# A change to a kernel

A Trainium2 kernel in raw Bass. Each change is traced through the code before it is run; then its result is given, and at the end why.

## The inputs

The reference program's inputs, by name, type and shape:

~~~text
x: float32 [16, 100, 256]
ctx_1024: float32 [16, 361, 256]
mask_Bx1x1xS2_ff1: float32 [16, 1, 1, 361]
L0_xattn_wq: float32 [256, 256]
L0_xattn_bq: float32 [256]
L0_xattn_wk: float32 [256, 256]
L0_xattn_bk: float32 [256]
L0_xattn_wv: float32 [256, 256]
L0_xattn_bv: float32 [256]
L0_xattn_wo: float32 [256, 256]
L0_xattn_bo: float32 [256]
L0_ffn_norm_g: float32 [256]
L0_ffn_norm_b: float32 [256]
L0_ffn_slot_g: float32 [256]
L0_ffn_slot_b: float32 [256]
L0_ffn_scale: float32 [1]
L0_ffn_slot_embeds: float32 [16, 64, 256]
L0_ffn_Wg: float32 [16, 256, 512]
L0_ffn_bg: float32 [16, 512]
L0_ffn_Wu: float32 [16, 256, 512]
L0_ffn_bu: float32 [16, 512]
L0_ffn_Wd: float32 [16, 512, 256]
L0_ffn_bd: float32 [16, 256]
~~~

## The kernel

This version passes the check below. Parts that the changes do not touch are left out, as marked.

~~~python
from contextlib import ExitStack
import concourse.bass as bass
from concourse import mybir
ALU = mybir.AluOpType
ACT = mybir.ActivationFunctionType
AX = mybir.AxisListType
F32 = mybir.dt.float32
F32R = mybir.dt.float32r
BF16 = mybir.dt.bfloat16
F16 = mybir.dt.float16
P = 128
BANK = 512
B, N, S, D = 16, 100, 361, 256
H = 16
HD = D // H
SCALE_INV = HD ** 0.5
# ... lines 17 to 42 stand in the diff
def kc_size(j):
    return KC if j < NKC - 1 else KLAST
def at(ap, b):
    v = ap[bass.ds(b, 1)]
    names = " ".join("abcd"[:len(v.shape) - 1])
    return v.rearrange(f"o {names} -> (o {names.split()[0]}) {' '.join(names.split()[1:])}")
def at_mid(t, b):
    return t[:, bass.ds(b, 1), :].rearrange("p o d -> p (o d)")
def v_part(t, r, j0, j1, kn):
    return t[0:kn, j0:j1, :, r * HD:(r + 1) * HD]
def v_heads(t, j0, j1, kn):
    return t[0:kn, j0:j1, :].rearrange("p j (h d) -> p j h d", d=HD)
def v_ps_heads(t, kn):
    return t[0:kn].rearrange("p j (h d) -> p j h d", d=HD)
SC = E * SL // P
SG = SC // 2
BH = B // 2
# ... lines 60 to 72 left out
def attention_phase(nc, ctx, a, keep):
    x, ctxT, mask = a["x"], a["ctxT"], a["mask"]
    x1_all, x_all = keep["x1"], keep["xn"]
    ident = keep["ident"]
    def sb(name, shape, dt):
# ... lines 78 to 115 stand in the diff
    slot_st, slot_mv, slot_rs = sb("slot_st", [P, SC, 6], F32), sb("slot_mv", [P, SC, 2], F32), sb("slot_rs", [P, SC], F32)
    slot_ve = sb("slot_ve", [P, SC], F32)
# ... lines 118 to 141 stand in the diff
            step(t, t, 0)
        trips = (B - 7) // NBUF
        with eng.Fori(0, trips) as trip:
            for i in range(NBUF):
                step(NBUF * trip + 3 + i, 3 + i, trip)
        for t in range(NBUF * trips + 3, B + 2):
# ... lines 148 to 155 stand in the diff
        else:
# ... lines 157 to 167 stand in the diff
    def _(sp):
        def load_w(n):
            sp.dma_start(w[n][:], a["w" + n].rearrange("(c p) n -> p c n", p=P)).then_inc(w_in[n], 16)
        def load_ctx(n, par, done=ctx_in[2]):
            sp.dma_start(cx[par][:], at(ctxT, n).rearrange("(c p) k -> p c k", p=P)).then_inc(done, 16)
# ... lines 173 to 175 left out
        load_ctx(1, 1, ctx_in[1])
        load_ctx(2, 2)
# ... lines 178 to 184 stand in the diff
            if maxima:
# ... lines 186 to 225 stand in the diff
            if keys:
                pool.wait_ge(ln_mv, p + 1)
                if t >= -2:
                    pool.wait_ge(xl_ready, p)
                pool.sem_inc(waited, 1)
# ... lines 231 to 268 stand in the diff
                pool.wait_ge(slot_gain, 2)
                nc.gpsimd.tensor_tensor(slot[:], slot[:], gain, ALU.mult).then_inc(slot_scaled, 1)
            if t == B - 2:
                pool.wait_ge(slot_scaled, 1)
                nc.gpsimd.tensor_tensor(slot[:], slot[:], bias, ALU.add).then_inc(slot_ready, 1)
        steps(pool, step)
    @block.vector
# ... lines 276 to 291 stand in the diff
            nc.vector.tensor_scalar(slot_b[:], slot_b[:], scale[:], None, ALU.mult).then_inc(slot_gain, 1)
            for j in range(SC):
                nc.vector.bn_stats(slot_st[:, j, :], slot[:, j, :]).then_inc(slot_stats, 1)
# ... lines 295 to 298 left out
            dve.wait_ge(slot_rstd, 1)
            for j in range(SC):
                nc.vector.tensor_scalar(slot[:, j, :], slot[:, j, :], slot_mv[:, j, 0:1], slot_rs[:, j:j + 1], ALU.subtract, ALU.mult).then_inc(slot_norm, 1)
# ... lines 302 to 312 stand in the diff
                dve.wait_ge(v_hi, 2 * n + g + 1)
                if t >= -1:
# ... lines 315 to 323 stand in the diff
            if s == AT["ln"] and keys:
                dve.wait_ge(x_in[0 if t < 1 else 1], 16)
                if t >= -2:
                    dve.wait_ge(ln_rstd, p)
                nc.vector.bn_stats(stats[:], at_mid(x_all, p)).then_inc(ln_stats, 1)
# ... lines 329 to 331 left out
            if s == AT["xl"] and keys:
                dve.wait_ge(ln_rstd, p + 1)
# ... lines 334 to 379 stand in the diff
        def step(b, t, trip):
# ... lines 381 to 386 stand in the diff
    @block.scalar
# ... lines 388 to 411 stand in the diff
                act.wait_ge(v_done, 2 * n + g + 1)
                if t >= 1:
                    act.wait_ge(pv_done, NHALF * b)
                nc.scalar.activation(v_part(v3[(t + 2) % NBUF], 0, j0, j1, kn), v_ps_heads(v_ps[g], kn), ACT.Copy).then_inc(v_hi, 1)
            def value_mid(g):
                j0, j1 = V_GROUPS[g]
# ... lines 418 to 456 stand in the diff
                    act.wait_ge(y_done, b - 1)
                nc.scalar.activation(attT[:], attT_ps, ACT.Copy).then_inc(attT_ready, 1)
            if values:
                for g in range(2):
                    if s == AT["v_hi"][g]:
                        value_hi(g)
                    if s == AT["v_mid"][g]:
                        value_mid(g)
        def step(b, t, trip):
            for s in range(SLOTS):
                part(s + SLOTS, b - 1, t - 1, trip)
                part(s, b, t, trip)
# ... lines 469 to 506 stand in the diff
                if i == 0:
                    pe.wait_ge(v_lo, 2 * b + 2)
                    pe.wait_ge(v_mid, 2 * b + 2)
                    if t >= 1:
                        pe.wait_ge(osum_ready, 2 * b)
# ... lines 512 to 518 stand in the diff
                                              skip_group_check=True)
                mm.then_inc(pv_done, 1)
            def keys_proj(c):
                if c == 0:
                    if t == -3:
                        pe.wait_ge(w_in["k"], 16)
                    if t < -1:
                        pe.wait_ge(ctx_in[t + 3], 16)
                    else:
# ... lines 528 to 534 stand in the diff
                for kc in range(2):
                    mm = nc.tensor.matmul(k_ps[c], w["k"][:, kc, c * P:(c + 1) * P], cx_p[:, kc, :], start=(kc == 0), stop=(kc == 1))
                mm.then_inc(k_done, 1)
            def values_proj(j):
                g = 0 if j < V_GROUPS[0][1] else 1
                kn = kc_size(j)
# ... lines 541 to 567 stand in the diff
                if s == AT["q"]:
                    if t == -3:
                        pe.wait_ge(w_in["q"], 16)
                    pe.wait_ge(xlT_ready, p + 1)
                    for c in range(2):
                        for kc in range(2):
                            mm = nc.tensor.matmul(q_ps[:, c, :], w["q"][:, kc, c * P:(c + 1) * P], xlT[:, kc, :], start=(kc == 0), stop=(kc == 1))
                    mm.then_inc(q_done, 1)
            if out:
                if s == AT["attT"]:
                    pe.wait_ge(att_ready, b)
                    if values:
                        pe.wait_ge(v_hi, 2 * n + 2)
                        pe.wait_ge(v_res, 2 * n + 2)
                    else:
                        pe.wait_ge(x1_ready, b - 1)
                    for c in range(2):
# ... lines 585 to 592 stand in the diff
                    mm.then_inc(y_done, 1)
            for j in range(NKC):
                if values and s == AT["v"][j]:
# ... lines 596 to 609 stand in the diff
                for g in range(SC // 2):
                    if g >= 2:
# ... lines 612 to 618 stand in the diff
    x1_all, xn_all, ident, neg_half, seT = keep["x1"], keep["xn"], keep["ident"], keep["neg_half"], keep["seT"]
    norm_g, norm_b = keep["norm_g"], keep["norm_b"]
    combine_dram, dispatch_dram = keep["combine_dram"], keep["dispatch_dram"]
    def sb(name, shape, dt):
        return ctx.enter_context(nc.sbuf_tensor(name, shape, dt))
    def sem(name):
        return ctx.enter_context(nc.semaphore(name))
    def psum(name, shape):
        return ctx.enter_context(nc.psum_tensor(name, shape, F32))
    bank_x = psum("rt_x", [P, BANK])
    logits = psum("rt_logits", [P, 2, BANK])
    lT_ps = psum("rt_lT", [P, 2, BANK])
    out_ps = psum("rt_out", [P, 2, BANK])
# ... lines 632 to 634 left out
    y1, y2, y3, xn = (sb(f"rt_{n}", [N, D], F32) for n in ("y1", "y2", "y3", "xn"))
# ... lines 636 to 641 left out
    l1_stats, l1_mv, l1_ve, l1_rs, l1_ready = (sem("l1_" + n) for n in ("stats", "mv", "ve", "rs", "ready"))
    l2_stats, l2_mv, l2_ve, l2_rs, l2_n, l2_g, xn_ready = (sem("l2_" + n) for n in ("stats", "mv", "ve", "rs", "n", "g", "ready"))
    xn_kept, xnT_done, xnT_ready, logits_done = sem("xn_kept"), sem("xnT_done"), sem("xnT_ready"), sem("logits_done")
    tokmax_ready, ecomb_ready, lcopy_ready, rz_ready = (sem(n) for n in ("tokmax_ready", "ecomb_ready", "lcopy_ready", "rz_ready"))
    lT_done, slotmax_ready, edisp_ready, rzs_ready, dispn_ready = (
        sem(n) for n in ("lT_done", "slotmax_ready", "edisp_ready", "rzs_ready", "dispn_ready"))
# ... lines 648 to 661 left out
    def _(sp):
        def step(b, t):
            weights, exps, logit, norm = stages(t)
# ... lines 665 to 675 left out
    def _(pool):
        def step(b, t):
            weights, exps, logit, norm = stages(t)
# ... lines 679 to 709 left out
    def _(dve):
        def part(s, b, t):
            weights, exps, logit, norm = stages(t)
# ... lines 713 to 770 left out
    def _(act):
        def part(s, b, t):
            weights, exps, logit, norm = stages(t)
# ... lines 774 to 788 left out
            for g in range(2):
# ... lines 790 to 795 left out
                if exps and s == AT_RT["e_disp"][g]:
                    act.wait_ge(slotmax_ready, 2 * b + g + 1)
                    for j in range(SG * g, SG * g + SG):
# ... lines 799 to 801 left out
                        nc.scalar.activation(e_disp[:, j, :], lT_ps[:, g, (j % SG) * N:(j % SG) * N + N], ACT.Exp,
                                             bias=neg_max_s[:, j:j + 1], accum_out=z_slot[:, j:j + 1]).then_inc(edisp_ready, 1)
# ... lines 804 to 819 left out
    def _(pe):
        def part(s, b, t):
            weights, exps, logit, norm = stages(t)
# ... lines 823 to 866 left out
def expert_weights(nc, ctx):
    def sb(name, shape, dt):
        return ctx.enter_context(nc.sbuf_tensor(name, shape, dt))
    def sems(name):
        return [ctx.enter_context(nc.semaphore(f"{name}{e}")) for e in range(2)]
    return {
# ... lines 873 to 880 left out
        "bias_in": ctx.enter_context(nc.semaphore("bias_in")),
# ... lines 882 to 886 left out
        src = at(a[n].rearrange("e (c p) f -> e p c f", p=P), 2 * pair + e)
# ... lines 888 to 905 left out
    def sb(name, shape, dt):
        return ctx.enter_context(nc.sbuf_tensor(name, shape, dt))
    def sem(name):
        return ctx.enter_context(nc.semaphore(name))
    def psum(name, shape):
        return ctx.enter_context(nc.psum_tensor(name, shape, F32))
# ... lines 912 to 959 left out
        for rounds, lo, hi in ((4 * E - 4, 0, BH), (4 * E - 2, BH, BH + 4), (4 * E, BH + 4, B)):
# ... lines 961 to 1172 left out
def build(nc, a, out):
    with ExitStack() as ctx:
        keep = {
            "x1": ctx.enter_context(nc.sbuf_tensor("x1", [N, B, D], F32)),
            "xn": ctx.enter_context(nc.sbuf_tensor("xn", [N, B, D], F32)),
            "ident": ctx.enter_context(nc.sbuf_tensor("ident", [P, P], F32)),
            "neg_half": ctx.enter_context(nc.sbuf_tensor("neg_half", [P, 1], F32)),
            "ident_set": ctx.enter_context(nc.semaphore("ident_set")),
            "rz": ctx.enter_context(nc.sbuf_tensor("rz", [N, B], F32)),
            "comb_stored": ctx.enter_context(nc.semaphore("comb_stored")),
            "disp_stored": ctx.enter_context(nc.semaphore("disp_stored")),
            "waited": ctx.enter_context(nc.semaphore("waited")),
            "combine_dram": nc.dram_tensor("combine", [SC, P, B, N], F32, kind="Internal").ap(),
# ... lines 1186 to 1198 left out
            keep["seT"] = early.enter_context(nc.sbuf_tensor("seT", [P, 2, E * SL], F32, side="right"))
# ... lines 1200 to 1235 left out
~~~

## The check

Each version is built for the chip and then run in the instruction-level simulator with its race detector on. The run must end, and the outputs must be finite and agree with the reference within bounds. A version can fail by a data race, a semaphore race, a deadlock, NaN or inf, wrong values, a read of memory that it has not written, or a refusal by the build. The simulator fills memory that was never written with NaN and refuses most reads of bytes that still belong to an earlier tile. The race detector takes semaphore waits and drains, with what follows from them, as order. Queue order serves between TensorE's matmuls and transposes, except in the row-tile case below; on another engine it does not order a compute instruction's write after an earlier compute instruction's read, whatever the distance. It also counts as data races, when nothing orders them, two engines on one PSUM bank and 32-partition quadrant, reads included; two matmuls from different row tiles of one tiling mode into one bank and quadrant; and two Pool instructions in which different Q7 cores both read or both write the same 16 partitions, the cores being counted from each operand's start partition. A wait on an engine's compute instruction covers its earlier compute instructions. Most reads of SBUF or PSUM bytes last written under another tensor's name are refused, padding included.

## Change 1, to the kernel above

~~~diff
--- before.py
+++ after.py
@@ -17,26 +17,28 @@
 MASK_ADD = 1e9
 LN_EPS = 1e-5
 E, SL, F = 16, 64, 512
-PRODUCTS = [(0, 0), (1, 0), (0, 1), (1, 1), (2, 0), (0, 2)]
-KQ_LOADS = 2 * len(PRODUCTS) + 1
-ROWS_A = HD * len(PRODUCTS) + 3
-ROWS_B = ROWS_A + 2
+PRODUCTS = [(0, 0), (1, 0), (0, 1)]
+KQ_LOADS = 4 * len(PRODUCTS) + 2
+TILE = 64
+ROW_MASK = HD * len(PRODUCTS)
+ROW_MAX = ROW_MASK + 2
+ROWS_A = ROW_MAX
+ROWS_B = TILE + ROW_MAX + 2
+SW = S + 1
 KC, NKC = 121, 3
 KLAST = S - KC * (NKC - 1)
 HH = H // 2
-HB = HH // 2
+NPAIR = H // 2
 NHALF = 2 * NKC
-NB = 2 * NHALF
-NG = H // 2
 NBUF = 3
 SLOTS = 15
 AT = {
-    "rows": 0, "max": 0, "heads": 2, "maxT": 8, "max_parts": 9,
-    "cols": 0, "exp": 1, "low": 5, "pv": 6,
+    "rows": (0, 1, 3, 4, 6, 7, 9, 10), "maxT": 11, "max_parts": 12,
+    "cols": 0, "exp": 1, "low": 3, "pv": 5,
     "v": (0, 1, 2), "v_hi": (2, 2), "v_res": (2, 3), "v_mid": (3, 6),
-    "sum": 0, "att_n": 1, "att": 2, "attT": 4, "attT_out": 4, "y": 5, "x1": 6,
-    "k": (4, 8), "k_out": (6, 9), "ln": 3, "xl": 4, "xlT": 7, "xlT_out": 8,
-    "q": 9, "q_out": 10, "kq_hi": 10, "kq_res": 11, "kq_mid": 12,
+    "sum": 0, "att": 1, "attT": 4, "attT_out": 4, "y": 5, "x1": 6,
+    "k": (4, 8), "k_hi": (6, 9), "k_lo": (6, 9), "ln": 3, "xl": 4, "xlT": 7, "xlT_out": 8,
+    "q": 9, "q_hi": 10, "q_lo": 10,
 }
 OW = 3 * HD + 1
 V_GROUPS = [(0, 2), (2, 3)]
@@ -78,38 +80,42 @@
         return ctx.enter_context(nc.sbuf_tensor(name, shape, dt))
     def sem(name):
         return ctx.enter_context(nc.semaphore(name))
-    def banks(name):
-        return [ctx.enter_context(nc.psum_tensor(f"{name}{i}", [P, BANK], F32)) for i in range(2)]
-    proj, rows_ps, cols_ps, out_ps = banks("at_proj"), banks("at_rows"), banks("at_cols"), banks("at_out")
+    def psum(name, shape):
+        return ctx.enter_context(nc.psum_tensor(name, shape, F32))
+    proj = [psum(f"at_proj{i}", [P, BANK]) for i in range(2)]
+    rows_ps, cols_ps = psum("at_rows", [P, 2, BANK]), psum("at_cols", [P, 2, BANK])
+    out_ps = [psum(f"at_out{i}", [P, BANK]) for i in range(2)]
     k_ps = [t[:, 0:S] for t in proj]
     xlT_ps = proj[0][:, 0:2 * N].rearrange("p (c n) -> p c n", c=2)
     q_ps = proj[0][:, 2 * N:4 * N].rearrange("p (c n) -> p c n", c=2)
     attT_ps = proj[1][:, 0:2 * N].rearrange("p (c n) -> p c n", c=2)
-    maxT_ps = rows_ps[0][0:H, S:S + N]
+    maxT_ps = rows_ps[0:H, 0, SW:SW + N]
     y_ps = proj[1][0:N, D:2 * D]
     v_ps = [proj[0][:, :].rearrange("p (j d) -> p j d", j=2), proj[1][:, D:2 * D].rearrange("p (j d) -> p j d", j=1)]
-    o_ps = [t[0:N, 0:HH * OW].rearrange("p (h w) -> p h w", h=HH) for t in out_ps]
+    o_ps = [t[:, 0:HH * OW].rearrange("p (e w) -> p e w", e=HH) for t in out_ps]
     w = {n: sb(f"w_{n}", [P, 2, D], F32) for n in ("q", "k", "v", "o")}
     bq, bk = sb("bq", [P, 2], F32), sb("bk", [P, 2], F32)
-    bv, bo = sb("bv", [N, D], F32), sb("bo", [N, D], F32)
-    mask_in, mask_f, mask_r = sb("mask_in", [B, S], F32), sb("mask_f", [B, S], F32), sb("mask_r", [B, S], F32)
-    mask_p = sb("mask_p", [B, 3, S], BF16)
+    bv_col, bv_bc = sb("bv_col", [P, 2], F32), sb("bv_bc", [P, 2, N], F32)
+    bo, bo_v = sb("bo", [N, D], F32), sb("bo_v", [N, D], F32)
+    mask_in, mask_f = sb("mask_in", [B, S], F32), sb("mask_f", [B, S], F32)
+    mask_p = sb("mask_p", [B, 2, SW], F32R)
     cx = [sb(f"cx{i}", [P, 2, S], F32) for i in range(NBUF)]
     stats, mv, rstd = sb("stats", [N, 6], F32), sb("mv", [N, 2], F32), sb("rstd", [N, 1], F32)
     var_eps, neg_half = sb("var_eps", [N, 1], F32), keep["neg_half"]
     xl, xlT = sb("xl", [N, D], F32), sb("xlT", [P, 2, N], F32)
-    kq_f, kq_r = sb("kq_f", [P, 2, S + N], F32), sb("kq_r", [P, 2, S + N], F32)
-    kq_p = sb("kq_p", [P, 2, 3, S + N], BF16)
-    kq = [sb(f"kq{i}", [ROWS_B, H, S + N], BF16) for i in range(NBUF)]
+    kq_n = sb("kq_n", [P, 2, 2, SW + N], F32R)
+    kt = [sb(f"kt{i}", [P, NPAIR, SW], F32R) for i in range(NBUF)]
+    qt = [sb(f"qt{i}", [P, NPAIR, 2 * N], F32R) for i in range(NBUF)]
+    one_rows = sb("one_rows", [2, NPAIR, N], F32R)
     v_r = sb("v_r", [KC, NKC, D], F32)
     v3 = [sb(f"v3_{i}", [KC, NKC, H, OW], BF16) for i in range(NBUF)]
-    head_max = sb("head_max", [N, H], F32)
-    max_p = sb("max_p", [H, 2, N], BF16)
+    head_max = sb("head_max", [N, 2, NPAIR], F32)
+    max_p = sb("max_p", [H, 2, N], F32R)
     p_f = [sb(f"p_f{i}", [KC, HH, N], F32) for i in range(NHALF)]
-    p_h = [sb(f"p_h{i}", [KC, HH, N], F16) for i in range(NHALF)]
-    p_l = [sb(f"p_l{i}", [KC, HH, N], F16) for i in range(NHALF)]
+    p_h = [sb(f"p_h{i}", [KC, HH, P], F16) for i in range(NHALF)]
+    p_l = [sb(f"p_l{i}", [KC, HH, P], F16) for i in range(NHALF)]
     o_sum, r_den = sb("o_sum", [N, H, HD], F32), sb("r_den", [N, H], F32)
-    att_n, att = sb("att_n", [N, H, HD], F32), sb("att", [N, D], F32)
+    att = sb("att", [N, D], F32)
     attT = sb("attT", [P, 2, N], F32)
     slot, seT = sb("slot", [P, SC, D], F32), keep["seT"]
     slot_g, slot_b, scale = sb("slot_g", [P, D], F32), sb("slot_b", [P, D], F32), sb("scale", [P, 1], F32)
@@ -118,24 +124,25 @@
     slot_in, slot_gain, slot_stats, slot_means, slot_var, slot_rstd, slot_norm, slot_scaled, slot_ready, seT_done, seT_ready = (
         sem(n) for n in ("slot_in", "slot_gain", "slot_stats", "slot_means", "slot_var", "slot_rstd", "slot_norm",
                          "slot_scaled", "slot_ready", "seT_done", "seT_ready"))
-    kq_dram = [nc.dram_tensor(f"kq_parts{i}", [D, 3, S + N], BF16, kind="Internal").ap() for i in range(NBUF)]
-    mask_dram = nc.dram_tensor("mask_parts", [B, 3, S], BF16, kind="Internal").ap()
+    kq_dram = [nc.dram_tensor(f"kq_parts{i}", [D, 2, SW + N], F32, kind="Internal").ap() for i in range(NBUF)]
+    mask_dram = nc.dram_tensor("mask_parts", [B, 2, SW], F32, kind="Internal").ap()
     w_in = {n: sem(f"w{n}_in") for n in w}
     bias_in, vec_in, mask_ld = sem("qk_bias_in"), sem("vec_in"), sem("mask_ld")
     mask_step, mask_done, mask_stored = sem("mask_step"), sem("mask_done"), sem("mask_stored")
-    rows_set, rows_set_pool, ones_set = sem("rows_set"), sem("rows_set_pool"), sem("ones_set")
+    kt_set, qt_zero, one_set, qt_set, pad_set, p_set, ones_set = (
+        sem("kt_set"), sem("qt_zero"), sem("one_set"), sem("qt_set"), sem("pad_set"), sem("p_set"), sem("ones_set"))
+    bvb_ready, bvo_done, bov_ready = sem("bvb_ready"), sem("bvo_done"), sem("bov_ready")
     ctx_in, x_in, base_ready = [sem(f"ctx_in{i}") for i in range(3)], [sem(f"x_in{i}") for i in range(2)], sem("base_ready")
     ln_stats, ln_mv, ln_var, ln_rstd, xl_ready = sem("ln_stats"), sem("ln_mv"), sem("ln_var"), sem("ln_rstd"), sem("xl_ready")
     xlT_done, xlT_ready, q_done, k_done, v_done = sem("xlT_done"), sem("xlT_ready"), sem("q_done"), sem("k_done"), sem("v_done")
-    k_f_ready, q_f_ready = sem("k_f_ready"), sem("q_f_ready")
-    kq_hi, kq_res, kq_mid, kq_lo = sem("kq_hi"), sem("kq_res"), sem("kq_mid"), sem("kq_lo")
+    k_hi, k_lo, q_hi, q_lo = sem("k_hi"), sem("k_lo"), sem("q_hi"), sem("q_lo")
     parts_stored, kq_in = sem("parts_stored"), [sem(f"kq_in{i}") for i in range(NBUF)]
     v_hi, v_res, v_mid, v_lo = sem("v_hi"), sem("v_res"), sem("v_mid"), sem("v_lo")
     s_done, max_ready, maxT_done, max_hi, max_lo = sem("s_done"), sem("max_ready"), sem("maxT_done"), sem("max_hi"), sem("max_lo")
     maxrow_in = sem("maxrow_in")
     st_done, p_f_ready, p_hi, p_lo_dve, p_lo_pool, pv_done = (
         sem("st_done"), sem("p_f_ready"), sem("p_hi"), sem("p_lo_dve"), sem("p_lo_pool"), sem("pv_done"))
-    osum_ready, rden_ready, attn_ready, att_ready = sem("osum_ready"), sem("rden_ready"), sem("attn_ready"), sem("att_ready")
+    osum_ready, rden_ready, att_ready = sem("osum_ready"), sem("rden_ready"), sem("att_ready")
     attT_done, attT_ready, y_done, x1_ready = sem("attT_done"), sem("attT_ready"), sem("y_done"), sem("x1_ready")
     def steps(eng, step):
         for t in range(-3, 3):
@@ -148,8 +155,8 @@
             step(t, t, 0)
     def stages(t):
         return 0 <= t - 1 < B, 0 <= t < B, 0 <= t + 1 < B, 0 <= t + 2 < B, 0 <= t + 3 < B
-    pool_halves = (1, 4)
-    dve_halves = [i for i in range(NHALF) if i not in pool_halves]
+    dve_halves = (3,)
+    pool_halves = [i for i in range(NHALF) if i not in dve_halves]
     def wait_p_lo(eng, b, i):
         if i in pool_halves:
             eng.wait_ge(p_lo_pool, b * len(pool_halves) + pool_halves.index(i) + 1)
@@ -157,11 +164,10 @@
             eng.wait_ge(p_lo_dve, b * len(dve_halves) + dve_halves.index(i) + 1)
     def low_part(eng, e, b, t, i, done):
         kn = kc_size(i // 2)
-        e.wait_ge(p_f_ready, NB * b + 2 * i + 2)
-        e.wait_ge(p_hi, NB * b + 2 * i + 2)
+        e.wait_ge(p_hi, NHALF * b + i + 1)
         if t >= 1:
             e.wait_ge(pv_done, NHALF * (b - 1) + i + 1)
-        eng.tensor_tensor(p_l[i][0:kn], p_f[i][0:kn], p_h[i][0:kn], ALU.subtract).then_inc(done, 1)
+        eng.tensor_tensor(p_l[i][0:kn, :, 0:N], p_f[i][0:kn], p_h[i][0:kn, :, 0:N], ALU.subtract).then_inc(done, 1)
     waited = keep["waited"]
     block = ctx.enter_context(nc.Block())
     @block.sync
@@ -178,7 +184,13 @@
         load_w("o")
         sp.dma_start(x_all[:, 4:B], x[4:B].rearrange("b n d -> n b d")).then_inc(x_in[1], 16)
         sp.wait_ge(mask_done, 1)
-        sp.dma_start(mask_dram, mask_p[:]).then_inc(mask_stored, 16)
+        sp.dma_start(mask_dram, mask_p[:].bitcast(F32)).then_inc(mask_stored, 16)
+        sp.wait_ge(one_set, 1)
+        for i in range(NBUF):
+            sp.wait_ge(qt_zero, i + 1)
+            for c in range(2):
+                row = TILE * c + ROW_MASK
+                sp.dma_start(qt[i][row:row + 2, :, N * c:N * c + N].bitcast(F32), one_rows[:].bitcast(F32)).then_inc(qt_set, 16)
         sp.wait_ge(mask_stored, 16)
         def step(b, t, trip):
             out, weights, maxima, values, keys = stages(t)
@@ -186,40 +198,45 @@
                 m, i = b + 1, (t + 1) % NBUF
                 sp.wait_ge(max_hi, m + 1)
                 sp.wait_ge(max_lo, m + 1)
-                for r in range(2):
-                    sp.dma_start(kq[i][ROWS_A + r:ROWS_A + r + 1, :, S:S + N], max_p[:, r, :]).then_inc(maxrow_in, 16)
+                for c in range(2):
+                    for r in range(2):
+                        row = TILE * c + ROW_MAX + r
+                        sp.dma_start(qt[i][row:row + 1, :, N * c:N * c + N].bitcast(F32), max_p[NPAIR * c:NPAIR * c + NPAIR, r, :].bitcast(F32)).then_inc(maxrow_in, 16)
                 if t + 4 < B:
                     sp.wait_ge(v_done, 2 * m + 2)
                     sp.sem_inc(waited, 1)
                     load_ctx(b + 4, (t + 4) % NBUF)
             if keys:
                 p, i = b + 3, (t + 3) % NBUF
+                sp.wait_ge(k_lo, 2 * p + 2)
+                sp.wait_ge(q_lo, 2 * p + 2)
+                sp.dma_start(kq_dram[i].rearrange("(c p) r k -> p c r k", p=P), kq_n[:].bitcast(F32)).then_inc(parts_stored, 16)
                 if weights:
-                    sp.wait_ge(st_done, NB * (b + 1))
+                    sp.wait_ge(st_done, NHALF * (b + 1))
                 if t < 0:
-                    if p < 2:
-                        sp.wait_ge(rows_set, p + 1)
-                    else:
-                        sp.wait_ge(rows_set_pool, 1)
-                sp.dma_start(kq[i][3 * 32:ROWS_A, :, 0:S],
-                             at(mask_dram, p).rearrange("r (o k) -> r o k", o=1).broadcast_to([3, H, S])
-                             ).then_inc(kq_in[i], 16)
-                sp.wait_ge(kq_hi, p + 1)
-                sp.wait_ge(kq_mid, p + 1)
-                sp.wait_ge(kq_lo, p + 1)
-                sp.dma_start(kq_dram[i].rearrange("(c p) r k -> p c r k", p=P), kq_p[:]).then_inc(parts_stored, 16)
+                    sp.wait_ge(kt_set, p + 1)
+                    sp.wait_ge(qt_set, 32 * NBUF)
+                for c in range(2):
+                    rows = slice(TILE * c + ROW_MASK, TILE * c + ROW_MAX)
+                    sp.dma_start(kt[i][rows, :, :].bitcast(F32), at(mask_dram, p).rearrange("r (o k) -> r o k", o=1).broadcast_to([2, NPAIR, SW])
+                                 ).then_inc(kq_in[i], 16)
                 sp.wait_ge(parts_stored, 16 * p + 16)
                 by_head = kq_dram[i].rearrange("(h d) r k -> d h r k", d=HD)
-                for n, (kp, qp) in enumerate(PRODUCTS):
-                    rows = slice(HD * n, HD * n + HD)
-                    sp.dma_start(kq[i][rows, :, 0:S], by_head[:, :, kp, 0:S]).then_inc(kq_in[i], 16)
-                    sp.dma_start(kq[i][rows, :, S:S + N], by_head[:, :, qp, S:S + N]).then_inc(kq_in[i], 16)
+                for c in range(2):
+                    hs = slice(NPAIR * c, NPAIR * c + NPAIR)
+                    for n, (kp, qp) in enumerate(PRODUCTS):
+                        rows = slice(TILE * c + HD * n, TILE * c + HD * n + HD)
+                        sp.dma_start(kt[i][rows, :, :].bitcast(F32), by_head[:, hs, kp, 0:SW]).then_inc(kq_in[i], 16)
+                        sp.dma_start(qt[i][rows, :, N * c:N * c + N].bitcast(F32), by_head[:, hs, qp, SW:SW + N]).then_inc(kq_in[i], 16)
         steps(sp, step)
     @block.gpsimd
     def _(pool):
         def residual(lo, hi):
-            nc.gpsimd.tensor_tensor(x1_all[:, lo:hi], x_all[:, lo:hi], bo[:].rearrange("p (o d) -> p o d", o=1).broadcast_to([N, hi - lo, D]),
+            nc.gpsimd.tensor_tensor(x1_all[:, lo:hi], x_all[:, lo:hi], bo_v[:].rearrange("p (o d) -> p o d", o=1).broadcast_to([N, hi - lo, D]),
                                     ALU.add).then_inc(base_ready, 1)
+        pool.memset(one_rows[:].bitcast(F32), 1.0).then_inc(one_set, 1)
+        for i in range(NBUF):
+            pool.memset(qt[i][:].bitcast(F32), 0.0).then_inc(qt_zero, 1)
         def step(b, t, trip):
             out, weights, maxima, values, keys = stages(t)
             p, n, m = b + 3, b + 2, b + 1
@@ -231,38 +248,30 @@
                 nc.gpsimd.tensor_scalar(var_eps[:], mv[:, 1:2], LN_EPS, None, ALU.add).then_inc(ln_var, 1)
                 pool.wait_ge(ln_var, p + 1)
                 nc.gpsimd.tensor_tensor(rstd[:], var_eps[:], neg_half[0:N, :], ALU.pow).then_inc(ln_rstd, 1)
-            if weights:
-                low_part(nc.gpsimd, pool, b, t, pool_halves[0], p_lo_pool)
-            if values:
-                for g, (j0, j1) in enumerate(V_GROUPS):
-                    kn = KC if j1 < NKC else KLAST
-                    pool.wait_ge(v_res, 2 * n + g + 1)
-                    pool.wait_ge(v_mid, 2 * n + g + 1)
-                    nc.gpsimd.tensor_tensor(v_part(v3[(t + 2) % NBUF], 2, j0, j1, kn), v_heads(v_r, j0, j1, kn),
-                                            v_part(v3[(t + 2) % NBUF], 1, j0, j1, kn), ALU.subtract).then_inc(v_lo, 1)
-            if weights:
-                for i in pool_halves[1:]:
+            def value_low(g):
+                j0, j1 = V_GROUPS[g]
+                kn = KC if j1 < NKC else KLAST
+                pool.wait_ge(v_res, 2 * n + g + 1)
+                pool.wait_ge(v_mid, 2 * n + g + 1)
+                nc.gpsimd.tensor_tensor(v_part(v3[(t + 2) % NBUF], 2, j0, j1, kn), v_heads(v_r, j0, j1, kn),
+                                        v_part(v3[(t + 2) % NBUF], 1, j0, j1, kn), ALU.subtract).then_inc(v_lo, 1)
+            for i in range(NHALF):
+                if weights and i in pool_halves:
                     low_part(nc.gpsimd, pool, b, t, i, p_lo_pool)
-            if keys:
-                pool.wait_ge(kq_res, p + 1)
-                pool.wait_ge(kq_mid, p + 1)
-                if t >= -2:
-                    pool.wait_ge(parts_stored, 16 * p)
-                nc.gpsimd.tensor_tensor(kq_p[:, :, 2, :], kq_r[:], kq_p[:, :, 1, :], ALU.subtract).then_inc(kq_lo, 1)
+                if values and i < 2:
+                    value_low(i)
             if t == -2:
                 pool.wait_ge(slot_means, SC)
                 nc.gpsimd.tensor_scalar(slot_ve[:], slot_mv[:, :, 1], LN_EPS, None, ALU.add).then_inc(slot_var, 1)
                 pool.wait_ge(slot_var, 1)
                 nc.gpsimd.tensor_tensor(slot_rs[:], slot_ve[:], neg_half[:].broadcast_to([P, SC]), ALU.pow).then_inc(slot_rstd, 1)
-                pool.wait_ge(slot_rstd, 1)
-                pool.memset(kq[2][3 * 32:ROWS_B, :, :], 1.0).then_inc(rows_set_pool, 1)
-                pool.wait_ge(rows_set_pool, 1)
-                pool.wait_ge(vec_in, 32)
+            if t == -1:
+                pool.wait_ge(bov_ready, 1)
                 pool.wait_ge(x_in[0], 16)
                 residual(0, 4)
-            if t in (-1, 0, 1):
+            if t in (0, 1, 2):
                 pool.wait_ge(x_in[1], 16)
-                residual(4 * t + 8, 4 * t + 12)
+                residual(4 * t + 4, 4 * t + 8)
             gain, bias = (v[:].rearrange("p (o d) -> p o d", o=1).broadcast_to([P, SC, D]) for v in (slot_g, slot_b))
             if t == B - 3:
                 pool.wait_ge(slot_norm, SC)
@@ -276,16 +285,27 @@
     def _(dve):
         for i in range(NBUF):
             dve.memset(v3[i][:, :, :, 3 * HD:OW], 1.0).then_inc(ones_set, 1)
+        dve.memset(kq_n[:, :, :, S:SW].bitcast(F32), 0.0).then_inc(pad_set, 1)
+        dve.memset(mask_p[:, :, S:SW].bitcast(F32), 0.0).then_inc(pad_set, 1)
+        for i in range(NBUF):
+            for c in range(2):
+                one = dve.memset(kt[i][TILE * c + 32:TILE * c + TILE, :, :].bitcast(F32), 1.0)
+            one.then_inc(kt_set, 1)
+        for i in range(NHALF):
+            dve.memset(p_h[i][:, :, N:P], 0.0).then_inc(p_set, 1)
+            dve.memset(p_l[i][:, :, N:P], 0.0).then_inc(p_set, 1)
         dve.wait_ge(mask_ld, 16)
         nc.vector.tensor_scalar(mask_f[:], mask_in[:], -1.0, MASK_ADD * SCALE_INV, ALU.add, ALU.mult).then_inc(mask_step, 1)
         dve.wait_ge(mask_step, 1)
-        nc.vector.tensor_copy(mask_p[:, 0, :], mask_f[:]).then_inc(mask_step, 1)
+        dve.wait_ge(pad_set, 2)
+        nc.vector.tensor_copy(mask_p[:, 0, 0:S], mask_f[:]).then_inc(mask_step, 1)
         dve.wait_ge(mask_step, 2)
-        nc.vector.tensor_tensor(mask_r[:], mask_f[:], mask_p[:, 0, :], ALU.subtract).then_inc(mask_step, 1)
-        dve.wait_ge(mask_step, 3)
-        nc.vector.tensor_copy(mask_p[:, 1, :], mask_r[:]).then_inc(mask_step, 1)
-        dve.wait_ge(mask_step, 4)
-        nc.vector.tensor_tensor(mask_p[:, 2, :], mask_r[:], mask_p[:, 1, :], ALU.subtract).then_inc(mask_done, 1)
+        nc.vector.tensor_tensor(mask_p[:, 1, 0:S], mask_f[:], mask_p[:, 0, 0:S].bitcast(F32), ALU.subtract).then_inc(mask_done, 1)
+        def bias_through_output():
+            dve.wait_ge(vec_in, 32)
+            nc.vector.tensor_copy(bv_bc[:], bv_col[:].rearrange("p (c o) -> p c o", o=1).broadcast_to([P, 2, N])).then_inc(bvb_ready, 1)
+            dve.wait_ge(bvo_done, 1)
+            nc.vector.tensor_tensor(bo_v[:], y_ps, bo[:], ALU.add).then_inc(bov_ready, 1)
         def slot_embeddings():
             dve.wait_ge(slot_in, 16 * 6)
             nc.vector.tensor_scalar(slot_g[:], slot_g[:], scale[:], None, ALU.mult).then_inc(slot_gain, 1)
@@ -302,11 +322,11 @@
         def part(s, b, t, trip):
             out, weights, maxima, values, keys = stages(t)
             p, n, m = b + 3, b + 2, b + 1
-            def head_maxima(h):
-                dve.wait_ge(s_done, H * m + h + 1)
-                if h == 0 and t >= 0:
+            def head_maxima(r):
+                dve.wait_ge(s_done, NPAIR * m + r + 1)
+                if r == 0 and t >= 0:
                     dve.wait_ge(maxT_done, m)
-                nc.vector.tensor_reduce(head_max[:, h:h + 1], rows_ps[h % 2][0:N, 0:S], AX.X, ALU.max).then_inc(max_ready, 1)
+                nc.vector.tensor_reduce(head_max[:, :, r], rows_ps[0:N, :, 0:S], AX.X, ALU.max).then_inc(max_ready, 1)
             def value_rest(g):
                 j0, j1 = V_GROUPS[g]
                 kn = KC if j1 < NKC else KLAST
@@ -315,9 +335,9 @@
                     dve.wait_ge(v_lo, 2 * n)
                 nc.vector.tensor_tensor(v_heads(v_r, j0, j1, kn), v_ps_heads(v_ps[g], kn),
                                         v_part(v3[(t + 2) % NBUF], 0, j0, j1, kn), ALU.subtract).then_inc(v_res, 1)
-            for h in range(H):
-                if maxima and s == AT["max"] + h // AT["heads"]:
-                    head_maxima(h)
+            for r in range(NPAIR):
+                if maxima and s == AT["rows"][r]:
+                    head_maxima(r)
             for i in dve_halves:
                 if weights and s == AT["low"] + 2 * i:
                     low_part(nc.vector, dve, b, t, i, p_lo_dve)
@@ -334,46 +354,46 @@
                 if t >= -2:
                     dve.wait_ge(xlT_done, p)
                 nc.vector.tensor_scalar(xl[:], at_mid(x_all, p), mv[:, 0:1], rstd[:], ALU.subtract, ALU.mult).then_inc(xl_ready, 1)
-                if t < -1:
-                    dve.memset(kq[p][3 * 32:ROWS_B, :, :], 1.0).then_inc(rows_set, 1)
             if s == AT["sum"] and out:
                 dve.wait_ge(pv_done, NHALF * b)
                 if t >= 2:
-                    dve.wait_ge(attn_ready, b - 1)
+                    dve.wait_ge(att_ready, b - 1)
                 for g in range(2):
                     hs = slice(HH * g, HH * g + HH)
-                    nc.vector.tensor_reduce(o_sum[:, hs, :], o_ps[g][:, :, 0:3 * HD].rearrange("p h (r d) -> p h d r", r=3),
+                    nc.vector.tensor_reduce(o_sum[:, hs, :], o_ps[g][0:N, :, 0:3 * HD].rearrange("p h (r d) -> p h d r", r=3),
                                             AX.X, ALU.add).then_inc(osum_ready, 1)
-                    nc.vector.reciprocal(r_den[:, hs], o_ps[g][:, :, 3 * HD]).then_inc(rden_ready, 1)
-            if s == AT["att_n"] and out:
+                    nc.vector.reciprocal(r_den[:, hs], o_ps[g][0:N, :, 3 * HD]).then_inc(rden_ready, 1)
+            if s == AT["att"] and out:
                 dve.wait_ge(osum_ready, 2 * b)
                 dve.wait_ge(rden_ready, 2 * b)
                 if t >= 2:
-                    dve.wait_ge(att_ready, b - 1)
-                nc.vector.tensor_tensor(att_n[:], o_sum[:], r_den[:].rearrange("p (h o) -> p h o", o=1).broadcast_to([N, H, HD]),
-                                        ALU.mult).then_inc(attn_ready, 1)
-            if s == AT["att"] and out:
-                dve.wait_ge(attn_ready, b)
-                dve.wait_ge(vec_in, 32)
-                if t >= 2:
                     dve.wait_ge(attT_done, b - 1)
-                nc.vector.tensor_tensor(att[:], att_n[:].rearrange("p h d -> p (h d)"), bv[:], ALU.add).then_inc(att_ready, 1)
-            if s == AT["kq_res"] and keys:
-                dve.wait_ge(kq_hi, p + 1)
-                if t >= -2:
-                    dve.wait_ge(kq_lo, p)
-                nc.vector.tensor_tensor(kq_r[:], kq_f[:], kq_p[:, :, 0, :], ALU.subtract).then_inc(kq_res, 1)
+                nc.vector.tensor_tensor(att[:].rearrange("n (c p d) -> n p c d", c=2, p=NPAIR), o_sum[:].rearrange("n (p c) d -> n p c d", c=2),
+                                        r_den[:].rearrange("n (p c o) -> n p c o", c=2, o=1).broadcast_to([N, NPAIR, 2, HD]),
+                                        ALU.mult).then_inc(att_ready, 1)
+            for c in range(2):
+                if s == AT["k_lo"][c] and keys:
+                    dve.wait_ge(k_hi, 2 * p + c + 1)
+                    if t >= -2:
+                        dve.wait_ge(parts_stored, 16 * p)
+                    nc.vector.scalar_tensor_tensor(kq_n[:, c, 1, 0:S], k_ps[c], bk[:, c:c + 1], kq_n[:, c, 0, 0:S].bitcast(F32),
+                                                   ALU.add, ALU.subtract).then_inc(k_lo, 1)
+            if s == AT["q_lo"] and keys:
+                for c in range(2):
+                    dve.wait_ge(q_hi, 2 * p + c + 1)
+                    nc.vector.scalar_tensor_tensor(kq_n[:, c, 1, SW:SW + N], q_ps[:, c, :], bq[:, c:c + 1], kq_n[:, c, 0, SW:SW + N].bitcast(F32),
+                                                   ALU.add, ALU.subtract).then_inc(q_lo, 1)
             if s == AT["x1"] and out:
                 dve.wait_ge(y_done, b)
-                dve.wait_ge(base_ready, 1 if t == 1 else 4)
+                dve.wait_ge(base_ready, 2 if t == 1 else 4)
                 nc.vector.tensor_tensor(at_mid(x1_all, b - 1), y_ps, at_mid(x1_all, b - 1), ALU.add).then_inc(x1_ready, 1)
             if s == AT["max_parts"] and maxima:
                 dve.wait_ge(maxT_done, m + 1)
                 if t >= 0:
-                    dve.wait_ge(maxrow_in, 32 * m)
+                    dve.wait_ge(maxrow_in, 64 * m)
                 nc.vector.tensor_scalar(max_p[:, 0, :], maxT_ps, -1.0, None, ALU.mult).then_inc(max_hi, 1)
                 dve.wait_ge(max_hi, m + 1)
-                nc.vector.scalar_tensor_tensor(max_p[:, 1, :], maxT_ps, -1.0, max_p[:, 0, :], ALU.mult, ALU.subtract).then_inc(max_lo, 1)
+                nc.vector.scalar_tensor_tensor(max_p[:, 1, :], maxT_ps, -1.0, max_p[:, 0, :].bitcast(F32), ALU.mult, ALU.subtract).then_inc(max_lo, 1)
             for g in range(2):
                 if s == AT["v_res"][g] and values:
                     value_rest(g)
@@ -381,6 +401,8 @@
             for s in range(SLOTS):
                 part(s + SLOTS, b - 1, t - 1, trip)
                 part(s, b, t, trip)
+            if t == -3:
+                bias_through_output()
             if t == -2:
                 slot_embeddings()
         steps(dve, step)
@@ -388,24 +410,20 @@
     def _(act):
         act.dma_start(x_all[:, 0:4], x[0:4].rearrange("b n d -> n b d")).then_inc(x_in[0], 16)
         act.dma_start(w["q"][:], a["wq"].rearrange("(c p) n -> p c n", p=P)).then_inc(w_in["q"], 16)
-        with nc.allow_non_contiguous_dma(reason="two small bias vectors, one value per partition"):
+        with nc.allow_non_contiguous_dma(reason="three small bias vectors, one value per partition"):
             act.dma_start(bk[:], a["bk"].rearrange("(c p) -> p c", p=P)).then_inc(bias_in, 16)
             act.dma_start(bq[:], a["bq"].rearrange("(c p) -> p c", p=P)).then_inc(bias_in, 16)
+            act.dma_start(bv_col[:], a["bv"].rearrange("(c p) -> p c", p=P)).then_inc(vec_in, 16)
         act.dma_start(mask_in[:], mask).then_inc(mask_ld, 16)
-        act.dma_start(bv[:], a["bv"].partition_broadcast(N)).then_inc(vec_in, 16)
         act.dma_start(bo[:], a["bo"].partition_broadcast(N)).then_inc(vec_in, 16)
         act.dma_start(slot[:], a["slot_embeds"].rearrange("(j two) s d -> (two s) j d", two=2)).then_inc(slot_in, 16)
         for t, n, rows in ((slot_g, "slot_g", P), (slot_b, "slot_b", P), (scale, "scale", P), (keep["norm_g"], "norm_g", N), (keep["norm_b"], "norm_b", N)):
             act.dma_start(t[:], a[n].partition_broadcast(rows)).then_inc(slot_in, 16)
         act.wait_ge(bias_in, 32)
+        act.wait_ge(pad_set, 2)
         def part(s, b, t, trip):
             out, weights, maxima, values, keys = stages(t)
             p, n, m = b + 3, b + 2, b + 1
-            def keys_out(c):
-                act.wait_ge(k_done, 2 * p + c + 1)
-                if t >= -2:
-                    act.wait_ge(kq_res, p)
-                nc.scalar.activation(kq_f[:, c, 0:S], k_ps[c], ACT.Identity, bias=bk[:, c:c + 1]).then_inc(k_f_ready, 1)
             def value_hi(g):
                 j0, j1 = V_GROUPS[g]
                 kn = KC if j1 < NKC else KLAST
@@ -418,39 +436,34 @@
                 kn = KC if j1 < NKC else KLAST
                 act.wait_ge(v_res, 2 * n + g + 1)
                 nc.scalar.activation(v_part(v3[(t + 2) % NBUF], 1, j0, j1, kn), v_heads(v_r, j0, j1, kn), ACT.Copy).then_inc(v_mid, 1)
-            u = s - AT["exp"]
-            if weights and u in range(NB):
-                i, kn = u // 2, kc_size(u // 4)
-                src = cols_ps[u % 2][0:kn, 0:HB * N].rearrange("p (h n) -> p h n", n=N)
-                hs = slice(HB * (u % 2), HB * (u % 2) + HB)
-                act.wait_ge(st_done, NB * b + u + 1)
-                if t >= 1:
-                    wait_p_lo(act, b - 1, i)
-                    act.wait_ge(pv_done, NHALF * (b - 1) + i + 1)
-                nc.scalar.activation(p_f[i][0:kn, hs], src, ACT.Exp, scale=1.0 / SCALE_INV).then_inc(p_f_ready, 1)
-                nc.scalar.activation(p_h[i][0:kn, hs], src, ACT.Exp, scale=1.0 / SCALE_INV).then_inc(p_hi, 1)
+            for u in range(NHALF):
+                if weights and s == AT["exp"] + 2 * u:
+                    kn = kc_size(u // 2)
+                    act.wait_ge(st_done, NHALF * b + u + 1)
+                    if t >= 1:
+                        wait_p_lo(act, b - 1, u)
+                    nc.scalar.activation(p_f[u][0:kn].rearrange("k (g e) n -> k g (e n)", g=2), cols_ps[0:kn, :, 0:4 * N],
+                                         ACT.Exp, scale=1.0 / SCALE_INV).then_inc(p_f_ready, 1)
+                    act.wait_ge(p_f_ready, NHALF * b + u + 1)
+                    if t >= 1:
+                        act.wait_ge(pv_done, NHALF * (b - 1) + u + 1)
+                    nc.scalar.activation(p_h[u][0:kn, :, 0:N], p_f[u][0:kn], ACT.Copy).then_inc(p_hi, 1)
             if keys:
                 for c in range(2):
-                    if s == AT["k_out"][c]:
-                        keys_out(c)
+                    if s == AT["k_hi"][c]:
+                        act.wait_ge(k_done, 2 * p + c + 1)
+                        if t >= -2:
+                            act.wait_ge(parts_stored, 16 * p)
+                        nc.scalar.activation(kq_n[:, c, 0, 0:S], k_ps[c], ACT.Identity, bias=bk[:, c:c + 1]).then_inc(k_hi, 1)
                 if s == AT["xlT_out"]:
                     act.wait_ge(xlT_done, p + 1)
                     if t >= -2:
                         act.wait_ge(q_done, p)
                     nc.scalar.activation(xlT[:], xlT_ps, ACT.Copy).then_inc(xlT_ready, 1)
-                if s == AT["q_out"]:
+                if s == AT["q_hi"]:
                     act.wait_ge(q_done, p + 1)
                     for c in range(2):
-                        nc.scalar.activation(kq_f[:, c, S:S + N], q_ps[:, c, :], ACT.Identity, bias=bq[:, c:c + 1]).then_inc(q_f_ready, 1)
-                if s == AT["kq_hi"]:
-                    act.wait_ge(k_f_ready, 2 * p + 2)
-                    act.wait_ge(q_f_ready, 2 * p + 2)
-                    if t >= -2:
-                        act.wait_ge(parts_stored, 16 * p)
-                    nc.scalar.activation(kq_p[:, :, 0, :], kq_f[:], ACT.Copy).then_inc(kq_hi, 1)
-                if s == AT["kq_mid"]:
-                    act.wait_ge(kq_res, p + 1)
-                    nc.scalar.activation(kq_p[:, :, 1, :], kq_r[:], ACT.Copy).then_inc(kq_mid, 1)
+                        nc.scalar.activation(kq_n[:, c, 0, SW:SW + N], q_ps[:, c, :], ACT.Identity, bias=bq[:, c:c + 1]).then_inc(q_hi, 1)
             if out and s == AT["attT_out"]:
                 act.wait_ge(attT_done, b)
                 if t >= 2:
@@ -469,38 +482,40 @@
             if t == B - 1:
                 for g in range(SC // 2):
                     act.wait_ge(seT_done, g + 1)
-                    nc.scalar.activation(seT[:, :, 2 * g * P:(2 * g + 2) * P], rows_ps[g % 2][:, :].rearrange("p (c s) -> p c s", c=2),
+                    nc.scalar.activation(seT[:, :, 2 * g * P:(2 * g + 2) * P], rows_ps[:, g % 2, :].rearrange("p (c s) -> p c s", c=2),
                                          ACT.Copy).then_inc(seT_ready, 1)
         steps(act, step)
     @block.tensor
     def _(pe):
         pe.wait_ge(keep["ident_set"], 2)
         pe.wait_ge(ones_set, NBUF)
+        pe.wait_ge(p_set, 2 * NHALF)
         def part(s, b, t, trip):
             out, weights, maxima, values, keys = stages(t)
             p, n, m = b + 3, b + 2, b + 1
-            def scores(h):
-                if h == 0:
+            def scores(r):
+                if r == 0:
                     turn = trip + (t + 1) // NBUF
                     pe.wait_ge(kq_in[(t + 1) % NBUF], 16 * KQ_LOADS * (turn + 1))
                     if t >= 0:
                         pe.wait_ge(max_lo, m)
-                if h >= 2 or t >= 0:
-                    pe.wait_ge(max_ready, H * m + h - 1)
-                k = kq[(t + 1) % NBUF]
-                nc.tensor.matmul(rows_ps[h % 2][0:N, 0:S], k[0:ROWS_A, h, S:S + N], k[0:ROWS_A, h, 0:S],
-                                 start=True, stop=True).then_inc(s_done, 1)
+                if r >= 1 or t >= 0:
+                    pe.wait_ge(max_ready, NPAIR * m + r)
+                k, q = kt[(t + 1) % NBUF], qt[(t + 1) % NBUF]
+                for c in range(2):
+                    rows = slice(TILE * c, TILE * c + ROWS_A)
+                    mm = nc.tensor.matmul(rows_ps[0:N, c, 0:SW], q[rows, r, N * c:N * c + N], k[rows, r, :], start=True, stop=True)
+                mm.then_inc(s_done, 1)
             def scores_t(u):
-                j, kn = u // 4, kc_size(u // 4)
+                j, kn = u // 2, kc_size(u // 2)
                 if u == 0:
-                    pe.wait_ge(maxrow_in, 32 * (b + 1))
-                if u >= 2 or t >= 1:
-                    pe.wait_ge(p_f_ready, NB * b + u - 1)
-                    pe.wait_ge(p_hi, NB * b + u - 1)
-                for e in range(HB):
-                    h = (u % 4) * HB + e
-                    mm = nc.tensor.matmul(cols_ps[u % 2][0:kn, e * N:e * N + N], kq[t % NBUF][0:ROWS_B, h, j * KC:j * KC + kn],
-                                          kq[t % NBUF][0:ROWS_B, h, S:S + N], start=True, stop=True)
+                    pe.wait_ge(maxrow_in, 64 * (b + 1))
+                if u >= 1 or t >= 1:
+                    pe.wait_ge(p_f_ready, NHALF * b + u)
+                for e in range(4):
+                    r = (u % 2) * 4 + e
+                    mm = nc.tensor.matmul(cols_ps[0:kn, e // 2, (e % 2) * 2 * N:(e % 2 + 1) * 2 * N], kt[t % NBUF][0:ROWS_B, r, j * KC:j * KC + kn],
+                                          qt[t % NBUF][0:ROWS_B, r, :], start=True, stop=True)
                 mm.then_inc(st_done, 1)
             def weighted(i):
                 j, kn = i // 2, kc_size(i // 2)
@@ -512,7 +527,7 @@
                         pe.wait_ge(rden_ready, 2 * b)
                 wait_p_lo(pe, b, i)
                 for e in range(HH):
-                    h = (i % 2) * HH + e
+                    h = (i % 2) * 4 + e // 2 + NPAIR * (e % 2)
                     for part, pt in enumerate((p_h, p_l)):
                         mm = nc.tensor.matmul(o_ps[i % 2][:, e, :], pt[i][0:kn, e, :], v3[t % NBUF][0:kn, j, h, :],
                                               start=(j == 0 and e == 0 and part == 0), stop=(j == NKC - 1 and part == 1),
@@ -528,7 +543,9 @@
                         pe.wait_ge(ctx_in[2], 16 * (p - 1))
                 if c == 1 and out:
                     pe.wait_ge(x1_ready, b)
-                elif values:
+                elif c == 1 and t == -2:
+                    pe.wait_ge(bov_ready, 1)
+                if values and not (c == 1 and out):
                     pe.wait_ge(v_hi, 2 * n + c + 1)
                     pe.wait_ge(v_res, 2 * n + c + 1)
                 cx_p = cx[(t + 3) % NBUF]
@@ -541,27 +558,30 @@
                 if j == 0:
                     if t == -2:
                         pe.wait_ge(w_in["v"], 16)
-                    pe.wait_ge(q_f_ready, 2 * n + 2)
+                    pe.wait_ge(q_lo, 2 * n + 2)
                 if g == 1:
-                    pe.wait_ge(k_f_ready, 2 * n + 2)
+                    pe.wait_ge(k_lo, 2 * n + 2)
+                    if t == -2:
+                        pe.wait_ge(bov_ready, 1)
                 cx_n = cx[(t + 2) % NBUF]
                 for kc in range(2):
                     mm = nc.tensor.matmul(v_ps[g][0:kn, j - V_GROUPS[g][0], :], cx_n[:, kc, j * KC:j * KC + kn], w["v"][:, kc, :],
                                           start=(kc == 0), stop=(kc == 1))
                 if j == V_GROUPS[g][1] - 1:
                     mm.then_inc(v_done, 1)
-            for h in range(H):
-                if maxima and s == AT["rows"] + h // AT["heads"]:
-                    scores(h)
-            if weights and s - AT["cols"] in range(NB):
-                scores_t(s - AT["cols"])
+            for r in range(NPAIR):
+                if maxima and s == AT["rows"][r]:
+                    scores(r)
+            for u in range(NHALF):
+                if weights and s == AT["cols"] + 2 * u:
+                    scores_t(u)
             if keys:
                 for c in range(2):
                     if s == AT["k"][c]:
                         keys_proj(c)
                 if s == AT["xlT"]:
                     pe.wait_ge(xl_ready, p + 1)
-                    pe.wait_ge(k_f_ready, 2 * p + 1)
+                    pe.wait_ge(k_lo, 2 * p + 1)
                     for c in range(2):
                         mm = nc.tensor.transpose(xlT_ps[:, c, :], xl[:, c * P:(c + 1) * P], ident[0:N, 0:N])
                     mm.then_inc(xlT_done, 1)
@@ -585,8 +605,6 @@
                         mm = nc.tensor.transpose(attT_ps[:, c, :], att[:, c * P:(c + 1) * P], ident[0:N, 0:N])
                     mm.then_inc(attT_done, 1)
                 if s == AT["y"]:
-                    if t == 1:
-                        pe.wait_ge(w_in["o"], 16)
                     pe.wait_ge(attT_ready, b)
                     for kc in range(2):
                         mm = nc.tensor.matmul(y_ps, attT[:, kc, :], w["o"][:, kc, :], start=(kc == 0), stop=(kc == 1))
@@ -596,14 +614,22 @@
                     values_proj(j)
             if maxima:
                 if s == AT["maxT"]:
-                    pe.wait_ge(max_ready, H * (m + 1))
-                    nc.tensor.transpose(maxT_ps, head_max[:], ident[0:N, 0:N]).then_inc(maxT_done, 1)
-            if weights and s - AT["pv"] in range(0, 2 * NHALF, 2):
-                weighted((s - AT["pv"]) // 2)
+                    pe.wait_ge(max_ready, NPAIR * (m + 1))
+                    nc.tensor.transpose(maxT_ps, head_max[:].rearrange("n c r -> n (c r)"), ident[0:N, 0:N]).then_inc(maxT_done, 1)
+            for i in range(NHALF):
+                if weights and s == AT["pv"] + 2 * i:
+                    weighted(i)
         def step(b, t, trip):
             for s in range(SLOTS):
                 part(s + SLOTS, b - 1, t - 1, trip)
                 part(s, b, t, trip)
+            if t == -3:
+                pe.wait_ge(w_in["o"], 16)
+                pe.wait_ge(bvb_ready, 1)
+                pe.wait_ge(k_lo, 2)
+                for kc in range(2):
+                    mm = nc.tensor.matmul(y_ps, bv_bc[:, kc, :], w["o"][:, kc, :], start=(kc == 0), stop=(kc == 1))
+                mm.then_inc(bvo_done, 1)
             if t == B - 1:
                 pe.wait_ge(slot_ready, 1)
                 pe.wait_ge(max_lo, B)
@@ -612,7 +638,7 @@
                         pe.wait_ge(seT_ready, g - 1)
                     for c in range(2):
                         for j in range(2):
-                            mm = nc.tensor.transpose(rows_ps[g % 2][:, (2 * c + j) * P:(2 * c + j + 1) * P], slot[:, 2 * g + j, c * P:(c + 1) * P], ident[:])
+                            mm = nc.tensor.transpose(rows_ps[:, g % 2, (2 * c + j) * P:(2 * c + j + 1) * P], slot[:, 2 * g + j, c * P:(c + 1) * P], ident[:])
                     mm.then_inc(seT_done, 1)
         steps(pe, step)
 def routing_phase(nc, ctx, a, keep):
~~~

### Trace

1. The hunks, in order.
 - Constants: three products, `KQ_LOADS` 14, `ROWS_A` 50, `ROWS_B` 116, `SW` 362, new `AT` slots.
 - Tensors: `rows_ps` and `cols_ps` become two-bank tensors. `kt`, `qt`, `kq_n`, `mask_p`, `max_p` are F32R; `p_h`/`p_l` are padded to 128 columns; `bv_col`, `bv_bc`, `bo_v` are new.
 - Semaphores: `k_hi`, `k_lo`, `q_hi`, `q_lo`, set-up semaphores, `bvo_done`, `bov_ready`.
 - `pool_halves` becomes five halves; `low_part` loses the `p_f_ready` wait.
 - SP: mask store, ones rows in `qt`, max rows, part store and 14 loads.
 - Pool: set-up memsets, low parts interleaved with `value_low`, `residual` moved to t = -1, 0, 1, 2.
 - DVE: set-up, `bias_through_output`, paired maxima, `att`, `k_lo`, `q_lo`, `base_ready` target.
 - ACT: one exp per half plus a copy, `k_hi`, `q_hi`.
 - PE: paired row-tile scores, four-pair transposed scores, head order, `bov_ready` waits, bias matmul, `seT` banks.

2. Space and counts. PSUM: `proj` 2 + `rows_ps` 2 + `cols_ps` 2 + `out_ps` 2 = 8 banks, which fits. Loads into `kq_in[i]`: 2 mask DMAs plus 2·3·2 = 12, so 14, equal to `KQ_LOADS`. `maxrow_in` gets four DMAs, 64 per sample, matching `64 * m` and `64 * (b + 1)`. The one-row DMAs give 3·2·16 = 96 = `32 * NBUF`. All agree.

3. Bytes read in the new operands. `kt` partitions 32:64 and 96:128 are set to 1.0. Product rows 0:48 and 64:112 and mask rows 48:50 and 112:114 come by DMA. Rows 50:52 and 114:116 stay one against the maxima in `qt`; rows 52:64 stay one against zeros. `K` = 116 reads nothing unset. Column 361 of `kq_n` and `mask_p` is zeroed before the first store. `p_h[:, :, N:P]` is zeroed under `p_set`, which PE awaits at 12. These reads are closed.

4. Row tiles. `scores` uses partitions 0:50 into bank 0 and 64:114 into bank 1. Could two row tiles meet in one bank? Index `c` selects both tile and bank, so they do not. `s_done` sits on the later matmul, and the Trainium skill's TensorE page states that matmuls finish in program order.

5. Head order. In `scores_t`, pair e lands in bank e//2 at column (e%2)·200, with halves c. Thus `p_f` slot x = 2e + c, head (u%2)·4 + e + 8c. `weighted` uses `(i % 2) * 4 + e // 2 + NPAIR * (e % 2)`, the same mapping. `att` unfolds `(p c)` to `(c p d)`. First half, slot 3: pair 1, c = 1, head 9, both sides. In `out_ps`, one `start` with 128 output columns clears all four quadrants. Values agree.

6. `kq_n` reuse. `k_hi` and `k_lo` wait for `parts_stored` 16p before overwriting; `q_hi` and `q_lo` follow them on their engines. SP stores after `k_lo` 2p+2 and `q_lo` 2p+2. DVE reads `bk` after `k_hi`, which ACT posts after `bias_in` 32. PE overwrites `k_ps[0]` with `xlT_ps` after `k_lo` 2p+1. The key chain holds, also by bank: `k_ps[0]` is in `proj[0]`, `k_ps[1]` in `proj[1]`.

7. Does the query chain hold by bank too? `q_ps` is `proj[0][:, 2 * N:4 * N]`, so both c lie in one bank, columns 200:300 and 300:400. At t = -3, p = 0, ACT runs:
 `act.wait_ge(q_done, p + 1)`, then for c = 0 and 1 `nc.scalar.activation(kq_n[:, c, 0, SW:SW + N], q_ps[:, c, :], ...).then_inc(q_hi, 1)`.
 DVE runs `dve.wait_ge(q_hi, 2 * p + c + 1)` and then reads `q_ps[:, c, :]`.
 For c = 0 the DVE wait passes at `q_hi` = 1, after ACT's first activation only. ACT's second activation reads `proj[0]`, all 128 partitions, at the same stage.
 No ACT wait separates it from DVE's c = 0 instruction, and no DVE wait orders the reverse. The PSUM page of the Trainium skill says that ScalarE and VectorE reads of one bank and quadrant collide even at disjoint columns. The check counts this pair. A middle trip such as p = 6 has targets 13 and 14 with the same gap, and p = 15 has 31 and 32. This is an unordered bank conflict in the first sample.

8. Bias through output. At t = -3 DVE posts `bvb_ready` and waits for `bvo_done`. PE posts that after `w_in["o"]`, `bvb_ready` and `k_lo` 2; all are reachable. `bov_ready` then gates PE's next uses of `proj[1]` and Pool's `residual(0, 4)`. No loop arises here.

9. Residual counts. `base_ready` becomes 1 at the end of Pool's step -1, 2 at step 0, 3 at step 1, and 4 only at the end of step 2. DVE's x1 at t = 1 needs 2, which is available. At t = 2 it needs 4 in slot 6. Can Pool reach the end of step 2 first?
 - Pool must pass `low_part` for i = 5, which waits `p_hi` 6·2 + 6 = 18.
 - ACT gives `p_hi` 18 after `st_done` 18.
 - PE posts `st_done` 18 from `scores_t(5)` in slot 0 + 10 = 10.
 - PE in slot 8 of that step runs `keys_proj(1)` with `out` true and waits `pe.wait_ge(x1_ready, b)`, that is 2.
 - `x1_ready` 2 comes from DVE's x1 at t = 2, which waits for `base_ready` 4.
 The cycle closes: PE, DVE, Pool, ACT, PE. The old code reached 4 at the end of step 1. This hang is also certain, five steps after the conflict in step 7.

10. Remaining places. `seT` transposes alternate banks of `rows_ps`, wait `max_lo` B first and then `seT_ready`. `low_part` reads `p_f` after `p_hi`, whose activation follows the exp. DMA sides are all F32 by `bitcast`, so none casts. Whether the builder limits odd F32R stationary widths such as 121 the Trainium skill does not say.

11. Forecast. Two faults are certain. The ACT and DVE reads of `proj[0]` at the query parts are unordered from t = -3, and a detector that is on during the run meets them before the `base_ready` cycle at t = 2. Should races be reported only after a completed run, the hang would show instead. The data race ranks first.

Verdict before the run: it fails with a data race (chance of passing: 3 in 100).

### Result

The version failed with a data race.

~~~text
PsumBankConflict: PSUM bank conflict (core 0): DVE READ(at_proj0) and the earlier Activation READ(at_proj0) both use PSUM bank 0, partitions 0-31, and nothing orders them: the earlier instruction is Activation instruction #18 and engine DVE is only synchronized with Activation instructions through #17.
Prior Instruction I-1717 : ACT Activation out=[dt.float32r@kq_n_set+1286:[[1848, 128], [1, 100]]] in=[dt.float32@at_proj0_set+300:[[512, 128], [1, 100]], dt.float32@bq_set+1:[[2, 128], [1, 1]], 1, 0] func=ActivationFunctionType.Identity  update:S[q_hi]++1
Current Instruction I-873 : DVE TensorScalarPtr wait:S[q_hi]>=1 out=[dt.float32r@kq_n_set+824:[[1848, 128], [1, 100]]] in=[dt.float32@at_proj0_set+200:[[512, 128], [1, 100]], dt.float32@bq_set:[[2, 128], [1, 1]], dt.float32@kq_n_set+362:[[1848, 128], [1, 100]]] op0=AluOpType.add reverse0=False op1=AluOpType.subtract reverse1=False apply_transpose=False is_tensor_scalar_addr=False is_scalar_tensor_tensor=True is_tensor_tensor_scan=False negate_second_output=False  update:S[q_lo]++1
~~~

## Trying a fix

Step 7 found this: DVE, released by `q_hi` >= 1, reads `at_proj0` at offset 200 while Activation #18 reads offset 300. DVE must await `q_hi` at `2 * p + 2`. Step 9's cycle lies behind it, so the `base_ready` target at t = 2 must become 3.

~~~diff
--- before.py
+++ after.py
@@ -381,10 +381,10 @@
             if s == AT["q_lo"] and keys:
                 for c in range(2):
-                    dve.wait_ge(q_hi, 2 * p + c + 1)
+                    dve.wait_ge(q_hi, 2 * p + 2)
                     nc.vector.scalar_tensor_tensor(kq_n[:, c, 1, SW:SW + N], q_ps[:, c, :], bq[:, c:c + 1], kq_n[:, c, 0, SW:SW + N].bitcast(F32),
                                                    ALU.add, ALU.subtract).then_inc(q_lo, 1)
             if s == AT["x1"] and out:
                 dve.wait_ge(y_done, b)
-                dve.wait_ge(base_ready, 2 if t == 1 else 4)
+                dve.wait_ge(base_ready, min(t + 1, 4))
                 nc.vector.tensor_tensor(at_mid(x1_all, b - 1), y_ps, at_mid(x1_all, b - 1), ALU.add).then_inc(x1_ready, 1)
             if s == AT["max_parts"] and maxima:
~~~

Both `q_hi` activations now precede either DVE read of `at_proj0`, and ACT needs nothing from `q_lo` before them, so no loop forms. At t = 2 the count 3 comes from Pool's step 1 and covers sample 1, which `residual(0, 4)` wrote; from t = 3 the count 4 comes from step 2. The remaining risk is a fault that the stop at t = -3 hid, in the row tiles, the transposed scores or the tail; the traced waits there agree. Chance of passing: 82 in 100.

The patched version passed the check.

The run confirms that the patched version has no race or deadlock left that the check sees; it was not run on a chip. The `q_hi` hunk cures the bank conflict and gives up only the overlap that collided. The `base_ready` hunk was not tested alone. Its count 3 at t = 2 asks for more order than sample 1 needs, since `residual(0, 4)` already gives count 1. So the statement before the run that the target must become 3 is too strong: on the code, any count from 1 to 3 covers sample 1 and breaks the cycle.

## Why change 1 failed

Two engines on one PSUM bank and quadrant conflict when nothing orders them, reads included and at disjoint columns too, by the check's statement and the PSUM page of the Trainium skill. Before the change ACT alone read `q_ps`, and DVE worked from `kq_f` in SBUF.

The second rule is that a wait must not ask for an increment that itself depends on what follows the wait; before the change Pool posted the fourth `base_ready` one step earlier.

A chip could be harmed: the page measured ScalarE and VectorE reads colliding, with an error and mostly wrong data. Whether these two overlap in time on a chip is not run.

The trace in hindsight. Step 7 decided it: it gave the pair, the bank and the value 1 that lets DVE through, and that holds. Recounted: 14 loads, 96 for `qt_set`, targets 13/14 at p = 6 and 31/32 at p = 15.

Step 9's second fault also holds on the code, but that hang was never run: the first fault stopped the failing version, and the patched version changes both places. The patched version lacks the cycle, because count 3 comes from the end of Pool's step 1, which needs `x1_ready` 1 and not 2.

Step 10's doubt about F32R widths is settled for build and simulator: the patched version passed with them.

To carry over. When a change makes a second engine read a PSUM result directly, check every pair of accesses by two engines, reads included, by bank and quadrant rather than by column: a wait per half lets one engine start while the other still reads the second half of the same bank.
